# A change to a kernel

A Trainium2 kernel in Tile for eight cores. Each change is traced through the code before it is run; then its result is given, and at the end why.

## The inputs

From the reference program:

~~~python
kernel_name = 'mk_macaron_d1_jaxref_r4_e87e2b'
~~~

The reference program's inputs, by name, type and shape, before any split over the cores:

~~~text
L0_attn_x: bfloat16 [16, 512, 256]
L0_attn_Wq: bfloat16 [256, 1024]
L0_attn_bq: bfloat16 [1024]
L0_attn_Wkv: bfloat16 [256, 2048]
L0_attn_bkv: bfloat16 [2048]
L0_attn_Wo: bfloat16 [1024, 256]
L0_attn_bo: bfloat16 [256]
L0_ffn_slot_query: bfloat16 [1, 16, 256]
L0_ffn_d_Wq: bfloat16 [256, 256]
L0_ffn_d_Wk: bfloat16 [256, 256]
L0_ffn_d_Wv: bfloat16 [256, 256]
L0_ffn_d_Wo: bfloat16 [256, 256]
L0_ffn_d_bq: bfloat16 [256]
L0_ffn_d_bk: bfloat16 [256]
L0_ffn_d_bv: bfloat16 [256]
L0_ffn_d_bo: bfloat16 [256]
L0_ffn_c_Wq: bfloat16 [256, 256]
L0_ffn_c_Wk: bfloat16 [256, 256]
L0_ffn_c_Wv: bfloat16 [256, 256]
L0_ffn_c_Wo: bfloat16 [256, 256]
L0_ffn_c_bq: bfloat16 [256]
L0_ffn_c_bk: bfloat16 [256]
L0_ffn_c_bv: bfloat16 [256]
L0_ffn_c_bo: bfloat16 [256]
L0_ffn_e_ln_g: bfloat16 [16, 256]
L0_ffn_e_ln_b: bfloat16 [16, 256]
L0_ffn_e_W1: bfloat16 [16, 256, 1024]
L0_ffn_e_b1: bfloat16 [16, 1024]
L0_ffn_e_Wg: bfloat16 [16, 256, 1024]
L0_ffn_e_bg: bfloat16 [16, 1024]
L0_ffn_e_W2: bfloat16 [16, 1024, 256]
L0_ffn_e_b2: bfloat16 [16, 256]
~~~

## The kernel

This version passes the check below. Parts that the changes do not touch are left out, as marked.

~~~python
import contextlib
import numpy as np
import ml_dtypes
import concourse.bass as bass
from concourse import mybir
from concourse.replica_groups import get_cc_xor_peer_info
F32 = mybir.dt.float32
BF16 = mybir.dt.bfloat16
F16 = mybir.dt.float16
ACT = mybir.ActivationFunctionType
ALU = mybir.AluOpType
AX = mybir.AxisListType
GROUPS = [list(range(8))]
EXP_SET = "natural_log_exp_and_others"
ALL8 = ("core_a", "core_b", "hbm")
def input_shard_spec():
    spec = {"L0_attn_x": (ALL8, None, None)}
    for n, nd in (("ln_g", 2), ("ln_b", 2), ("W1", 3), ("b1", 2), ("Wg", 3), ("bg", 2), ("W2", 3), ("b2", 2)):
        spec["L0_ffn_e_" + n] = (ALL8,) + (None,) * (nd - 1)
    return spec
C_ID, C_NEG, C_BDM, C_SEL, C_FIRST = np.cumsum([0, 128, 128, 8, 16]).tolist()
C_BS, C_OBD, C_EX, C_CAUS, C_COS, C_SIN, C_END = np.cumsum([C_FIRST, 512, 128, 1024, 128, 512, 512]).tolist()
# ... lines 23 to 41 left out
class Bank:
    def __init__(self, tc):
        self.tc, self.first = tc, None
    def mm(self, out, lhsT, rhs, stop=False):
        nc = self.tc.nc
        i = nc.tensor.matmul(out, lhsT=lhsT, rhs=rhs, start=self.first is None, stop=stop, skip_group_check=True)
        if self.first is None:
            self.first = i
        else:
            self.tc.add_manual_dep(
                i.ins, self.first.ins.name,
                mybir.DependencyInfo(mybir.DependencyClass.NoSync, mybir.DependencyReason.DATA),
                reason="bank clear first",
            )
        return i
def kernel(tc, ins, outs):
    nc = tc.nc
    out = outs[0]
    I = {k[3:]: v.ap() if hasattr(v, "ap") and callable(v.ap) else v for k, v in ins.items()}
    consts_d = nc.inline_tensor(_consts(), name="consts")
    with tc.sbuf_pool(name="w", bufs=1) as W, tc.sbuf_pool(name="a", bufs=1) as A, \
            tc.sbuf_pool(name="tl", bufs=2) as TL, tc.sbuf_pool(name="t", bufs=1) as T, \
            tc.psum_pool(name="ps", bufs=2) as PS:
        def big():
            return PS.tile([128, 2, 512], F32, name="s", bufs=2)
        def otile():
            return PS.tile([128, 2, 512], F32, name="o", bufs=1)
        def gt(shape, dt=F32):
            return PS.tile(shape, dt, name="g", bufs=2)
        def bank():
            return Bank(tc)
        first = contextlib.ExitStack()
        HP = first.enter_context(tc.sbuf_pool(name="hp", bufs=1, reuse_waits="tile"))
        nc.scalar.preload_act_table_set(EXP_SET)
        x0 = [A.tile([128, 4, 256], BF16, name="x0_%d" % b) for b in range(2)]
        xd = I["attn_x"].rearrange("b (t p) d -> p b t d", p=128)
        cst = W.tile([128, C_END], BF16, name="cst")
        def load2(name, cols, eng, pool=W):
            t = pool.tile([128, 2, cols], BF16, name="w_" + name)
            eng.dma_start(out=t[:], in_=I[name].rearrange("(k p) n -> p k n", p=128))
            return t
        R_DQ, R_DV, R_DBO, R_N1 = 0, 2, 4, 6
        R_G, R_B, R_B2, R_CQ, R_CK, R_CV, R_BQ, R_BK, R_BV, R_N = (6 + np.cumsum([0, 4, 4, 4, 2, 2, 2, 8, 8, 8])).tolist()
        stg1 = A.tile([R_N1, 128], BF16, name="stg1")
        stg = A.tile([R_N - R_N1, 128], BF16, name="stg")
        cols = lambda nm: I[nm].rearrange("(r c) -> r c", c=128)
        ecols = lambda nm: I[nm].rearrange("e (r c) -> (e r) c", c=128)
        SY = nc.sync
# ... lines 90 to 92 left out
        slot = A.tile([16, 256], BF16, name="slot")
# ... lines 94 to 106 left out
        eb = W.tile([32, 128], BF16, name="eb")
# ... lines 108 to 110 left out
        eW1 = W.tile([128, 2, 2, 1024], BF16, name="eW1")
        eWg = W.tile([128, 2, 2, 1024], BF16, name="eWg")
        eW2 = W.tile([128, 2, 8, 256], BF16, name="eW2")
        SY.dma_start(out=eW1[:], in_=I["ffn_e_W1"].rearrange("e (k p) f -> p e k f", p=128))
        SY.dma_start(out=eWg[:], in_=I["ffn_e_Wg"].rearrange("e (k p) f -> p e k f", p=128))
        cbo = A.tile([128, 256], BF16, name="cbo")
# ... lines 117 to 123 left out
        wqk = W.tile([128, 2, 2, 1024], BF16, name="wqk")
        SY.dma_start(out=wqk[:, 0], in_=I["attn_Wq"].rearrange("(k p) n -> p k n", p=128))
        SY.dma_start(out=wqk[:, 1], in_=wkv[:, :, 0:1024])
        aWv = W.tile([128, 2, 1024], BF16, name="aWv")
        SY.dma_start(out=aWv[:], in_=wkv[:, :, 1024:2048])
        aWo = W.tile([128, 8, 256], BF16, name="aWo")
        SY.dma_start(out=aWo[:], in_=I["attn_Wo"].rearrange("(k p) n -> p k n", p=128))
        abo = A.tile([128, 256], BF16, name="abo")
# ... lines 132 to 142 left out
        ident16 = W.tile([128, 128], F16, name="ident16")
        ident32 = W.tile([128, 128], F32, name="ident32")
        sel32 = W.tile([128, 16], F32, name="sel32")
# ... lines 146 to 148 left out
        epst = W.tile([128, 1], F32, name="epst")
        nc.vector.memset(epst[:], 1e-5)
        onet = W.tile([128, 1], F32, name="onet")
        nc.vector.memset(onet[:], 1.0)
        mean32 = W.tile([128, 128], F32, name="mean32")
        nc.vector.memset(mean32[:], 1.0 / 256.0)
        def split(pool, name, src, hp, eng=None, **kw):
            hi = pool.tile(list(src.shape), F16, name=name + "h", **kw)
            (eng or nc.vector.tensor_copy)(out=hi[:], in_=src)
            if not hp:
                return [hi]
            lo = pool.tile(list(src.shape), F16, name=name + "l", **kw)
            nc.vector.tensor_tensor(out=lo[:], in0=src, in1=hi[:], op=ALU.subtract)
            return [hi, lo]
        def terms(a, b):
            return [(x, y) for i, x in enumerate(a) for j, y in enumerate(b) if i + j < 2]
        def rstd_of(var_ap, n, name):
            ln = TL.tile([128, n], F32, name="ln" + name)
            p = var_ap.shape[0]
            nc.scalar.activation(out=ln[0:p], in_=var_ap, func=ACT.Ln, bias=epst[0:p, :])
            rs = TL.tile([128, n], F32, name="rs" + name)
            nc.scalar.activation(out=rs[0:p], in_=ln[0:p], func=ACT.Exp, scale=-0.5)
            return rs
        def layernorm_T(x, xnT, hp, pool=TL, ps=gt):
            dt = F32 if hp else xnT[0].dtype
            xn = pool.tile([128, 4, 256], dt, name="xn%d" % hp, bufs=1)
            tl = {}
            def stats():
                st = TL.tile([128, 4, 6], F32, name="st")
                mv = tl["mv"] = TL.tile([128, 4, 2], F32, name="mv")
                for t in range(4):
                    nc.vector.bn_stats(out=st[:, t, :], in_=x[:, t, :])
                for t in range(4):
                    nc.vector.bn_aggr(out=mv[:, t, :], in_=st[:, t, :])
            def scale():
                mv = tl["mv"]
                rs = rstd_of(mv[:, :, 1], 4, "a")
                nb = TL.tile([128, 4], F32, name="nb")
                nc.vector.scalar_tensor_tensor(out=nb[:], in0=mv[:, :, 0], scalar=-1.0, in1=rs[:], op0=ALU.mult, op1=ALU.mult)
                for t in range(4):
                    if t % 2 == 0:
                        nc.scalar.activation(out=xn[:, t, :], in_=x[:, t, :], func=ACT.Identity,
                                             bias=nb[:, t:t + 1], scale=rs[:, t:t + 1])
                    else:
                        nc.vector.tensor_scalar(out=xn[:, t, :], in0=x[:, t, :], scalar1=rs[:, t:t + 1],
                                                scalar2=nb[:, t:t + 1], op0=ALU.mult, op1=ALU.add)
# ... lines 195 to 210 left out
            def stats_scale():
                stats()
                scale()
            return [(stats, scale) if hp and pool is not TL else stats_scale, turn]
        def exchange(dst, src):
            with tc.collective(replica_groups=GROUPS, shared_outs=[dst], sems=1) as cc:
                (recv,) = cc.sems
                inc = cc.remote_dma_broadcast_einops(dst, src, remote_sem=recv, rearrange="R p S f -> S p R f")
                cc.wait_inc(recv, inc, acquire=[dst])
        B2 = range(2)
        def halves(f):
            return [lambda: f(0), lambda: f(1)]
        def go(*fs):
            for f in fs:
                if isinstance(f, (list, tuple)):
                    go(*f)
                else:
                    f()
        F = {}
        def names(fs, ns):
            flat = []
            def walk(x):
                for f in x:
                    walk(f) if isinstance(f, (list, tuple)) else flat.append(f)
            walk(fs)
            F.update(zip(ns.split(), flat, strict=True))
        def order(text):
            for n in text.split():
                F[n]()
        def first_attention(x, b, xnT, hp, pool, VdL, S, ps=gt):
            np_ = 2 if hp else 1
            dAp = dA[:np_]
            mx = T.tile([128, 2], F16, name="mx", bufs=2)
            PT = [(T, pool)[n].tile([128, 4, 256], F16, name="PT%d" % n, bufs=2) for n in range(np_)]
            U = T.tile([128, 2, 128], F32, name="U", bufs=2)
            tl = {}
            attn = S["attn"] = T.tile([128, 2, 16], F32 if hp else F16, name="attn%d" % hp, bufs=2)
            def peak():
                for i in range(2):
                    sp = ps([128, 512])
                    for k in range(2):
                        nc.tensor.matmul(sp[:], lhsT=dA[0][:, k, i * 128:(i + 1) * 128], rhs=xnT[0][:, k, :],
                                         start=k == 0, stop=k == 1)
                    nc.vector.tensor_reduce(out=mx[:, i:i + 1], in_=sp[:], axis=AX.X, op=ALU.max)
# ... lines 255 to 269 left out
            def weigh(t2):
                sb_ = tl[t2] = ps([128, 512])
                bk = bank()
                for tt in range(2):
                    t = t2 * 2 + tt
                    o_ = sb_[:, tt * 256:(tt + 1) * 256]
                    for k in range(2):
                        for xp_, ap_ in terms(xnT, dAp):
                            bk.mm(o_, xp_[:, k, t * 128:(t + 1) * 128], ap_[:, k, :])
                    for i in range(2):
                        bk.mm(o_[:, i * 128:(i + 1) * 128], mx[:, i:i + 1].broadcast_to([128, 128]), negI, stop=i == 1)
            def weights(t2):
                src = tl[t2][:].rearrange("p (t c) -> p t c", t=2)
                ts_ = slice(2 * t2, 2 * t2 + 2)
                if hp:
                    P32 = pool.tile([128, 2, 256], F32, name="P32", bufs=2)
                    nc.scalar.activation(out=P32[:], in_=src, func=ACT.Exp)
                    nc.scalar.copy(out=PT[0][:, ts_], in_=P32[:])
                    nc.vector.tensor_tensor(out=PT[1][:, ts_], in0=P32[:], in1=PT[0][:, ts_], op=ALU.subtract)
                else:
                    nc.scalar.activation(out=PT[0][:, ts_], in_=src, func=ACT.Exp)
            def mix():
                op = ps([128, 2, 129])
                rr = T.tile([128, 2], F32, name="rr", bufs=2)
# ... lines 294 to 307 left out
            def gather_heads():
                ap_ = ps([128, 2, 16])
                for i in range(2):
                    nc.tensor.matmul(ap_[:, i, :], lhsT=U[:, i, :], rhs=sel32[:], start=True, stop=True)
                for i in range(2):
                    nc.vector.tensor_scalar(out=attn[:, i, :], in0=ap_[:, i, :], scalar1=bias[:, R_DV + i:R_DV + i + 1],
                                            scalar2=None, op0=ALU.add)
            return layernorm_T(x, xnT, hp, pool, ps) + [peak, values] + halves(weigh) + halves(weights) + [mix, gather_heads]
        def send_slots(S, hp, ps=gt):
# ... lines 317 to 324 left out
            o_s = T.tile([128, 8, 4], F32, name="o_s", bufs=2)
# ... lines 326 to 328 left out
            S["o_r"] = A.tile([128, 2, 8, 4], F32, name="o_r", bufs=2)
            exchange(S["o_r"][:, 0], o_s[:])
        def experts(S, hp, ps=gt):
# ... lines 332 to 334 left out
            def slot_stats():
                oo = S["o_r"]
                nc.vector.tensor_tensor(out=oo[:, 1], in0=oo[:, 0], in1=oo[:, 0], op=ALU.mult)
                stp = tl["st"] = gt([128, 2, 16])
                for k in range(2):
                    nc.tensor.matmul(stp[:].rearrange("p n (r e) -> p n r e", e=2), lhsT=mean32[:],
                                     rhs=oo[:].rearrange("p n r (k e) -> p n r k e", k=2)[:, :, :, k, :], start=k == 0, stop=k == 1)
            def slot_norm():
# ... lines 343 to 345 left out
                m2 = T.tile([128, 16], F32, name="m2")
                var = T.tile([128, 16], F32, name="var")
                lnv = T.tile([128, 16], F32, name="lnv")
                rs = T.tile([128, 16], F32, name="rsx")
                cg = T.tile([128, 8, 4], F32, name="cg")
                nc.scalar.activation(out=m2[:], in_=stp[:, 0, :], func=ACT.Square)
                nc.vector.tensor_tensor(out=var[:], in0=stp[:, 1, :], in1=m2[:], op=ALU.subtract)
                nc.scalar.activation(out=lnv[:], in_=var[:], func=ACT.Ln, bias=epst[:])
                nc.scalar.activation(out=rs[:], in_=lnv[:], func=ACT.Exp, scale=-0.5)
                spread = lambda a: a.rearrange("p (r e) -> p r e", e=2).unsqueeze(2).broadcast_to([128, 8, 2, 2])
                cgv = cg[:].rearrange("p r (k e) -> p r k e", k=2)
                nc.vector.tensor_tensor(out=cgv, in0=orv, in1=spread(stp[:, 0, :]), op=ALU.subtract)
                cgf = cg[:].rearrange("p r y -> p (r y)")
                nc.vector.tensor_tensor(out=cgf, in0=cgf, in1=flat(rep_["g"]), op=ALU.mult)
                nc.vector.tensor_tensor(out=cgv, in0=cgv, in1=spread(rs[:]), op=ALU.mult)
                hT = tl["hT"] = T.tile([128, np_, 8, 2, 2], F16, name="hT%d" % hp)
                hp_ = [hT[:, n].rearrange("p r k e -> p (r k e)") for n in range(np_)]
                if hp:
                    h32 = T.tile([128, 8, 4], F32, name="h32")
                    hf = h32[:].rearrange("p r y -> p (r y)")
                    nc.vector.tensor_tensor(out=hf, in0=cgf, in1=flat(rep_["b"]), op=ALU.add)
                    nc.vector.tensor_copy(out=hp_[0], in_=hf)
                    nc.vector.tensor_tensor(out=hp_[1], in0=hf, in1=hp_[0], op=ALU.subtract)
                else:
                    nc.vector.tensor_tensor(out=hp_[0], in0=cgf, in1=flat(rep_["b"]), op=ALU.add)
                obT = tl["obT"] = T.tile([128, 8, 4], F32, name="obT")
                nc.gpsimd.tensor_tensor(out=obT[:].rearrange("p r y -> p (r y)"), in0=o_r.rearrange("p r y -> p (r y)"),
                                        in1=flat(rep_["b2"]), op=ALU.add)
            def up():
                hT = tl["hT"]
                zp = tl["z"] = ps([128, 512 if hp else 256])
                zp = zp[:].rearrange("p (w e f n c) -> p w e f n c", w=2, e=2, f=8, n=np_)
                bk = bank()
                bk.mm(zp.rearrange("p w e f n c -> p (w e f) (n c)"), eb[:], bsel.rearrange("p (m c) -> p m c", c=16)[:, :, 0:8 * np_])
                for w, Wt in enumerate((eW1, eWg)):
                    for e in range(2):
                        for f in range(8):
                            for k in range(2):
                                bk.mm(zp[:, w, e, f], Wt[:, e, k, f * 128:(f + 1) * 128], hT[:, :, :, k, e], stop=k == 1)
            def silu():
                zp = tl["z"]
                if hp:
                    z = T.tile([128, 256], F32, name="z")
# ... lines 389 to 395 left out
                u = tl["u"] = T.tile([128, 2, 128], F32, name="u")
                uf = u[:].rearrange("p w c -> p (w c)")
                nc.scalar.activation(out=uf, in_=zf, func=ACT.Exp, scale=-1.0)
                nc.scalar.activation(out=uf, in_=uf, func=ACT.Ln, bias=onet[:])
                nc.scalar.activation(out=uf, in_=uf, func=ACT.Exp, scale=-1.0)
                tl["zf"] = zf
            def gate():
                u = tl["u"]
                uf = u[:].rearrange("p w c -> p (w c)")
                nc.vector.tensor_tensor(out=uf, in0=tl["zf"], in1=uf, op=ALU.mult)
                ug = tl["ug"] = T.tile([128, np_, 2, 8, 8], F16, name="ug%d" % hp)
                gf = [ug[:, n].rearrange("p e f c -> p (e f c)") for n in range(np_)]
                if hp:
                    ug32 = T.tile([128, 128], F32, name="ug32")
                    nc.vector.tensor_tensor(out=ug32[:], in0=u[:, 0, :], in1=u[:, 1, :], op=ALU.mult)
                    nc.vector.tensor_copy(out=gf[0], in_=ug32[:])
                    nc.vector.tensor_tensor(out=gf[1], in0=ug32[:], in1=gf[0], op=ALU.subtract)
                else:
                    nc.vector.tensor_tensor(out=gf[0], in0=u[:, 0, :], in1=u[:, 1, :], op=ALU.mult)
            def down():
                ug = tl["ug"]
# ... lines 417 to 422 left out
                y_s = T.tile([128, 8, 4], F32, name="y_s", bufs=2)
# ... lines 424 to 427 left out
                S["y_r"] = A.tile([128, 8, 4], F32, name="y_r", bufs=2)
                exchange(S["y_r"][:], y_s[:])
            return [slot_stats, slot_norm, up, silu, gate, down]
        def project_q(xnT, hp, S, ps=None):
            np_ = 2 if hp else 1
            qT = S["qT"] = [A.tile([128, 2, 512], F16, name="qT%d" % n, bufs=2) for n in range(np_)]
            qps = {}
            def mm(i):
                if ps is None and i == 0:
                    qps["t"] = otile()
                qp = qps[i] = ps([128, 512]) if ps else qps["t"][:, i, :]
                for k in range(2):
                    for n in range(np_):
                        nc.tensor.matmul(qp[:], lhsT=cWq[:, k, i * 128:(i + 1) * 128], rhs=xnT[n][:, k, :],
                                         start=k == 0 and n == 0, stop=k == 1 and n == np_ - 1)
            def add(i):
                qp = qps[i][:]
                bq = bias[:, R_CQ + i:R_CQ + i + 1]
                nc.scalar.activation(out=qT[0][:, i, :], in_=qp, func=ACT.Identity, bias=bq)
                if hp:
                    nc.vector.scalar_tensor_tensor(out=qT[1][:, i, :], in0=qp, scalar=bq, in1=qT[0][:, i, :],
                                                   op0=ALU.add, op1=ALU.subtract)
            return halves(mm) + [halves(add)]
        def second_attention(S, b, x, x_out, hp, ps=gt):
            np_ = 2 if hp else 1
            tl = {}
            def keys_values():
                yv = S["y_r"][:].rearrange("p r (k e) -> p k r e", k=2)
                oT = [T.tile([128, 2, 16], F16, name="oT%d" % n) for n in range(np_)]
                ov_ = [t[:].rearrange("p k (r e) -> p k r e", e=2) for t in oT]
                nc.vector.tensor_copy(out=ov_[0], in_=yv)
                if hp:
                    nc.vector.tensor_tensor(out=ov_[1], in0=yv, in1=ov_[0], op=ALU.subtract)
                kvp = gt([128, 2, 2, 16])
                bk = bank()
# ... lines 463 to 467 left out
                k32 = T.tile([128, 2, 16], F32 if hp else F16, name="k32_%d" % hp)
                v16 = T.tile([128, 2, 16], F16, name="v16")
                for w, r0, sc, dst in ((0, R_CK, 0.25, k32), (1, R_CV, 1.0, v16)):
                    for i in range(2):
                        nc.vector.tensor_scalar(out=dst[:, i, :], in0=kvp[:, w, i, :],
                                                scalar1=bias[:, r0 + i:r0 + i + 1], scalar2=sc, op0=ALU.add, op1=ALU.mult)
                kk = split(T, "kk", k32[:], True) if hp else [k32]
                def blocks(eng, nm, src):
                    t = T.tile([128, 2, 128], F16, name=nm)
                    eng.tensor_tensor(out=t[:].rearrange("p i (h s) -> p i h s", h=8),
                                      in0=src[:].unsqueeze(2).broadcast_to([128, 2, 8, 16]),
                                      in1=bdm.unsqueeze(1).unsqueeze(3).broadcast_to([128, 2, 8, 16]), op=ALU.mult)
                    return t
                tl["k"] = [blocks(nc.vector, "BDk%d" % n, kk[n]) for n in range(np_)]
                tl["v"] = blocks(nc.gpsimd, "BDv", v16)
            def row_max(a):
                s1 = ps([128, 512])
                for tt in range(2):
                    for i in range(2):
                        t = 2 * a + tt
                        nc.tensor.matmul(s1[:, tt * 256 + i * 128:tt * 256 + (i + 1) * 128],
                                         lhsT=S["qT"][0][:, i, t * 128:(t + 1) * 128], rhs=tl["k"][0][:, i, :],
                                         start=True, stop=True)
                mx = tl["mx", a] = T.tile([128, 32], F16, name="mxc", bufs=4)
                nc.vector.tensor_reduce(out=mx[:], in_=s1[:].rearrange("p (n s) -> p n s", s=16), axis=AX.X, op=ALU.max)
            def max_T(a):
                mp = gt([32, 128], F16)
                nc.tensor.transpose(mp[:], tl["mx", a][:], ident16[:])
                mT = tl["mT", a] = T.tile([32, 128], F16, name="mT", bufs=4)
                nc.vector.tensor_copy(out=mT[:], in_=mp[:])
            def values_out():
                vop = gt([128, 2, 256])
                for i in range(2):
                    nc.tensor.matmul(vop[:, i, :], lhsT=tl["v"][:, i, :], rhs=cWo[:, i, :], start=True, stop=True)
                VO = tl["VO"] = T.tile([128, 2, 256], F16, name="VO", bufs=2)
                nc.vector.scalar_tensor_tensor(out=VO[:], in0=vop[:], scalar=0.5, in1=cbo[:].unsqueeze(1).broadcast_to([128, 2, 256]),
                                               op0=ALU.mult, op1=ALU.add)
            def probs(a):
                P = tl["P", a] = T.tile([128, 2, 256], F16, name="PTc", bufs=4)
                s2 = ps([128, 2, 256])
                bk = bank()
                for i in range(2):
                    for bd_, q_ in terms(tl["k"], S["qT"]):
                        bk.mm(s2[:, i, :], bd_[:, i, :], q_[:, i, 256 * a:256 * a + 256])
                for i in range(2):
                    for tt in range(2):
                        bk.mm(s2[:, i, tt * 128:(tt + 1) * 128], expd[0:32, tt, i, :], tl["mT", a][:], stop=True)
                nc.scalar.activation(out=P[:], in_=s2[:], func=ACT.Exp)
            def normalise(a):
                P = tl["P", a]
                lp = ps([128, 2, 256])
                nc.tensor.matmul(lp[:], lhsT=onesBD, rhs=P[:], start=True, stop=True)
                lnl = T.tile([128, 2, 256], F32, name="lnl", bufs=2)
                nc.scalar.activation(out=lnl[:], in_=lp[:], func=ACT.Ln)
                rl = T.tile([128, 2, 256], F16, name="rl", bufs=2)
                nc.scalar.activation(out=rl[:], in_=lnl[:], func=ACT.Exp, scale=-1.0)
                nc.vector.tensor_tensor(out=P[:], in0=P[:], in1=rl[:], op=ALU.mult)
            def finish(a):
                xp = ps([128, 512])
                bk = bank()
                for i in range(2):
                    for tt in range(2):
                        bk.mm(xp[:, tt * 256:(tt + 1) * 256], tl["P", a][:, i, tt * 128:(tt + 1) * 128], tl["VO"][:, i, :], stop=i == 1)
                sl = slice(2 * a, 2 * a + 2)
                nc.vector.tensor_tensor(out=x_out[:, sl, :], in0=xp[:].rearrange("p (t d) -> p t d", t=2),
                                        in1=x[:, sl, :], op=ALU.add)
            return [keys_values, halves(row_max), halves(max_T), values_out, halves(probs), halves(normalise), halves(finish)]
        def alt(shape, dt=F32):
            t = big()
            n = int(np.prod(shape[1:]))
            v = t[:].rearrange("p a c -> p (a c)")
            if dt != F32:
                v = v.bitcast(dt)
            v = v[:, 0:n]
            return v if len(shape) == 2 else v.rearrange("p (a c) -> p a c", a=shape[1])
        x1 = [A.tile([128, 4, 256], F32, name="x1_%d" % b) for b in B2]
# ... lines 544 to 547 left out
        slotT = HP.tile([128, 2, 16], BF16, name="slotT")
# ... lines 549 to 553 left out
        dWkT = HP.tile([128, 2, 256], BF16, name="dWkT")
        nc.vector.tensor_copy(out=dWkT[:], in_=wps[:])
        bias = W.tile([128, R_N], F32, name="bias")
# ... lines 557 to 564 left out
        qT16 = HP.tile([128, 2, 16], F32, name="qT16")
        for i in range(2):
            nc.vector.tensor_scalar(out=qT16[:, i, :], in0=qps[:, i, :], scalar1=bias[:, R_DQ + i:R_DQ + i + 1],
                                    scalar2=0.25, op0=ALU.add, op1=ALU.mult)
        BDq = HP.tile([128, 2, 128], F32, name="BDq")
        for i in range(2):
            nc.vector.tensor_tensor(
                out=BDq[:, i, :].rearrange("p (h s) -> p h s", h=8),
                in0=qT16[:, i, :].unsqueeze(1).broadcast_to([128, 8, 16]),
                in1=bdm.unsqueeze(2).broadcast_to([128, 8, 16]), op=ALU.mult)
        BDq2 = split(HP, "BDq", BDq[:], True)
        aps = gt([128, 2, 256])
# ... lines 577 to 582 left out
        Vd = [W.tile([128, 4, 2, 129], F16, name="Vd%d" % b) for b in B2]
        VdL = [HP.tile([128, 4, 2, 128], F16, name="VdL%d" % b) for b in B2]
        for b in B2:
            nc.gpsimd.memset(Vd[b][:, :, :, 128:129].rearrange("p t i o -> p (t i o)"), 1.0)
        dcT = W.tile([128, 8, 2, 2], F32, name="dcT")
        for k in range(2):
            nc.gpsimd.tensor_scalar(
                out=dcT[:, :, k], in0=slotT[:, k, :].rearrange("p (r e) -> p r e", e=2),
                scalar1=bias[:, R_DBO + k:R_DBO + k + 1], scalar2=None, op0=ALU.add)
        bps = gt([128, R_N - R_N1], BF16)
        nc.tensor.transpose(bps[:], stg[:], ident[0:R_N - R_N1, 0:R_N - R_N1])
        nc.vector.tensor_copy(out=bias[:, R_N1:R_N], in_=bps[:])
        biasP = W.tile([128, 2], F32, name="biasP")
# ... lines 596 to 598 left out
        wqkP = W.tile([128, 2, 2, 128], BF16, name="wqkP")
        def permute():
            for h in range(2):
                nc.gpsimd.tensor_copy(
                    out=wqkP[:].rearrange("p w k (a b j) -> p (w k) a b j", a=2, b=2)[:, :, :, h, :],
                    in_=wqk[:, :, :, 0:128].rearrange("p w k (a b j) -> p (w k) a b j", a=2, b=2)[:, :, :, 1 - h, :])
        rep_ = {}
        for nm, r0 in (("g", R_G), ("b", R_B), ("b2", R_B2)):
            rep_[nm] = W.tile([128, 8, 2, 2], F32, name="rep" + nm)
            for k in range(2):
                nc.gpsimd.tensor_copy(out=rep_[nm][:, :, k],
                                      in_=bias[:, r0 + k:r0 + 4:2].unsqueeze(1).broadcast_to([128, 8, 2]))
        nc.gpsimd.tensor_scalar(out=cbo[:], in0=cbo[:], scalar1=1.0 / 32.0, scalar2=None, op0=ALU.mult)
        xnT = [[A.tile([128, 2, 512], F16, name="xnT%d" % n, bufs=2) for n in range(2)] for b in B2]
        d0 = first_attention(x0[0], 0, xnT[0], True, HP, VdL[0], S1[0])
        d1 = first_attention(x0[1], 1, xnT[1], True, HP, VdL[1], S1[1], alt)
        def ot(shape):
            return otile()[:].rearrange("p a c -> p (a c)")[:, 0:shape[1]]
# ... lines 617 to 619 left out
        q1 = project_q(xnT[1], True, S1[1])
        s0 = lambda: send_slots(S1[0], True)
        s1 = lambda: send_slots(S1[1], True, alt)
        THREE = {mybir.EngineType.PE, mybir.EngineType.DVE, mybir.EngineType.Activation, mybir.EngineType.Pool}
        xn1T = [A.tile([128, 2, 512], BF16, name="xn1T%d" % b) for b in B2]
        n0, n1 = (layernorm_T(x1[b], [xn1T[b]], False) for b in B2)
        names(d0, "la0 lb0 t0 p0 v0 w00 w01 x00 x01 m0 h0")
        names(d1, "la1 lb1 t1 p1 v1 w10 w11 x10 x11 m1 h1")
        names([s0, s1, permute], "s0 s1 pm")
        for b, (e, c, q, n) in enumerate(((e0, c0, q0, n0), (e1, c1, q1, n1))):
            names([e, c, q, n], " ".join(x + str(b) for x in "st no up si ga do kv ra rb ma mb vo pa pb na nb fa fb qa qb qc qd ns nt".split()))
        order("la0 lb0 t0")
        with tc.manual_schedule(engines=THREE):
            order("""p0 w00 w01 la1 x00 x01 pm v0 lb1 m0 h0 s0 t1 qa0 qb0 st0 no0 p1 up0 si0 ga0 v1 do0 w10 qc0 qd0 w11
                kv0 ra0 rb0 ma0 mb0 x10 x11 pa0 pb0 na0 vo0 nb0 fa0 fb0 ns0 m1 qa1 qb1 nt0 h1 s1 qc1 qd1""")
        first.close()
        x2 = [A.tile([128, 4, 256], F32, name="x2_%d" % b) for b in B2]
        Rall = [A.tile([128, 8, 2, 4], F32, name="Rall%d" % b) for b in B2]
        xn2T = [[A.tile([128, 2, 512], F16, name="xnT0", bufs=2)] for b in B2]
        x3 = [A.tile([128, 4, 256], BF16, name="x0_%d" % b) for b in B2]
        S2 = [{}, {}]
        OFF = [0, 512, 896, 1152, 1280]
        def qk_project(b, c, w, qk):
            pp = gt([128, 512])
            for k in range(2):
                nc.tensor.matmul(pp[:], lhsT=wqk[:, w, k, bass.ds(128 * c, 128)], rhs=xn1T[b][:, k, :], start=k == 0, stop=k == 1)
            nc.scalar.activation(out=qk[:, w, :], in_=pp[:], func=ACT.Identity, bias=bias[:, bass.ds((R_BQ, R_BK)[w] + c, 1)])
        def swap_halves(qs, qk):
            for h in range(4):
                g = h ^ 1
                nc.sync.dma_start(out=qs[32 * h:32 * h + 32], in_=qk[32 * g:32 * g + 32])
        def rotate(qr, qk, qs, after=None):
            for t, cs in ((qk, cosT), (qs, sinT)):
                i = nc.vector.tensor_tensor(out=t[:], in0=t[:], in1=cs.unsqueeze(1).broadcast_to([128, 2, 512]), op=ALU.mult)
                if after is not None:
                    tc.add_manual_dep(i.ins, after.ins.name,
                                      mybir.DependencyInfo(mybir.DependencyClass.NoSync, mybir.DependencyReason.DATA),
                                      reason="rotation order")
            nc.vector.tensor_tensor(out=qr[:], in0=qk[:], in1=qs[:], op=ALU.add)
        def v_project(Va, b, t, hf, ps=gt):
            vp = ps([128, 512])
            for k in range(2):
                nc.tensor.matmul(vp[:], lhsT=xn1T[b][:, k, t * 128:(t + 1) * 128],
                                 rhs=aWv[:, k, 512 * hf:512 * hf + 512], start=k == 0, stop=k == 1)
            nc.vector.tensor_copy(out=Va[:, t, 8 * hf:8 * hf + 8, 0:64], in_=vp[:].rearrange("p (h d) -> p h d", h=8))
        def to_OT(dst, c, Os):
            tp = gt([128, 512], BF16)
            for i in range(4):
                nc.tensor.transpose(tp[:, i * 128:(i + 1) * 128], Os[:, i].rearrange("p h d -> p (h d)"), ident)
            nc.vector.tensor_scalar(out=dst, in0=tp[:], scalar1=bias[:, bass.ds(R_BV + c, 1)], scalar2=None, op0=ALU.add)
        def add_bias(b):
            nc.gpsimd.tensor_tensor(out=x1[b][:], in0=x1[b][:], in1=abo[:].unsqueeze(1).broadcast_to([128, 4, 256]), op=ALU.add)
        def out_begin(OT, cs):
            xp = big()
            bks = [bank(), bank()]
            out_more(OT, cs, xp, bks)
            return xp, bks
        def out_more(OT, cs, xp, bks):
            for t in range(4):
                for c in cs:
                    bks[t // 2].mm(xp[:, t // 2, (t % 2) * 256:(t % 2) * 256 + 256], OT[:, c, t * 128:(t + 1) * 128], aWo[:, c, :],
                                   stop=c == 7)
        def out_end(b, xp):
            for t2 in range(2):
                sl = slice(2 * t2, 2 * t2 + 2)
                nc.vector.tensor_tensor(out=x2[b][:, sl, :], in0=xp[:, t2, :].rearrange("p (t d) -> p t d", t=2),
                                        in1=x1[b][:, sl, :], op=ALU.add)
        def count_safe(b):
            R_ = Rall[b][:].rearrange("p c h i -> p (c h i)")
            hi_ok = TL.tile([128, 64], F32, name="hi_ok", bufs=1)
            nc.vector.tensor_scalar(out=hi_ok[:], in0=R_, scalar1=1e25, scalar2=None, op0=ALU.is_le)
            ok = TL.tile([128, 64], F32, name="ok", bufs=1)
            nc.vector.scalar_tensor_tensor(out=ok[:], in0=R_, scalar=1e-25, in1=hi_ok[:], op0=ALU.is_ge, op1=ALU.mult)
            okc = TL.tile([128, 2], F32, name="okc", bufs=1)
            nc.vector.tensor_reduce(out=okc[:, 0:1], in_=ok[:], axis=AX.X, op=ALU.min)
            nc.vector.memset(okc[:, 1:2], 1.0)
            okp = gt([128, 1])
            nc.tensor.matmul(okp[0:1, :], lhsT=okc[:, 0:1], rhs=okc[:, 1:2], start=True, stop=True)
            oki = TL.tile([1, 1], mybir.dt.int32, name="oki", bufs=2)
            nc.vector.tensor_copy(out=oki[:], in_=okp[0:1, :])
            return oki
        def with_max(b, oki, OT):
            n_ok = nc.values_load(oki[0:1, 0:1], min_val=0, max_val=128)
            with tc.If(n_ok < 128, preferred_fallthrough_block=False):
                with tc.sbuf_pool(name="tb%d" % b, bufs=1) as TB:
                    Vb = TB.tile([128, 4, 128], BF16, name="Vb")
                    qk = TB.tile([128, 2, 512], BF16, name="qkb")
                    qs = TB.tile([128, 2, 512], BF16, name="qsb")
                    qr = TB.tile([128, 2, 512], BF16, name="qrb")
                    Os = TB.tile([128, 4, 2, 64], BF16, name="Osb")
                    with tc.For_i(0, 8, 1) as c:
                        vp = gt([128, 512])
                        for t in range(4):
                            for k in range(2):
                                nc.tensor.matmul(vp[:, t * 128:(t + 1) * 128], lhsT=xn1T[b][:, k, t * 128:(t + 1) * 128],
                                                 rhs=aWv[:, k, bass.ds(128 * c, 128)], start=k == 0, stop=k == 1)
                        nc.vector.tensor_copy(out=Vb[:].rearrange("p t d -> p (t d)"), in_=vp[:])
                        for w in range(2):
                            qk_project(b, c, w, qk)
                        swap_halves(qs, qk)
                        rotate(qr, qk, qs)
                        for i in range(4):
                            for hh in range(2):
                                hs = slice(64 * hh, 64 * hh + 64)
                                sp = gt([128, 512])
                                nc.tensor.matmul(sp[:], lhsT=qr[hs, 0, i * 128:(i + 1) * 128], rhs=qr[hs, 1, :], start=True, stop=True)
                                sm = TB.tile([128, 512], F32, name="sm")
                                nc.vector.tensor_copy(out=sm[:], in_=sp[:])
                                nc.gpsimd.affine_select(out=sm[:], in_=sm[:], pattern=[[-1, 512]], compare_op=ALU.is_ge,
                                                        fill=-3.0e38, base=128 * i, channel_multiplier=1)
                                nm = TB.tile([128, 1], F32, name="nm")
                                nc.vector.tensor_reduce(out=nm[:], in_=sm[:], axis=AX.X, op=ALU.max)
                                nc.vector.tensor_scalar(out=sm[:], in0=sm[:], scalar1=nm[:], scalar2=None, op0=ALU.subtract)
                                ls = TB.tile([128, 1], F32, name="ls")
                                nc.scalar.activation(out=sm[:], in_=sm[:], func=ACT.Exp, scale=0.125, accum_out=ls[:])
                                lr = TB.tile([128, 1], F32, name="lr")
                                nc.vector.reciprocal(out=lr[:], in_=ls[:])
                                pn = TB.tile([128, 512], BF16, name="pn")
                                nc.vector.tensor_scalar(out=pn[:], in0=sm[:], scalar1=lr[:], scalar2=None, op0=ALU.mult)
                                tp = gt([128, 512], BF16)
                                for j in range(i + 1):
                                    nc.tensor.transpose(tp[:, j * 128:(j + 1) * 128], pn[:, j * 128:(j + 1) * 128], ident)
                                pt = TB.tile([128, 512], BF16, name="pt")
                                nc.vector.tensor_copy(out=pt[:, 0:128 * (i + 1)], in_=tp[:, 0:128 * (i + 1)])
                                op = gt([128, 64])
                                for j in range(i + 1):
                                    nc.tensor.matmul(op[:], lhsT=pt[:, j * 128:(j + 1) * 128], rhs=Vb[:, j, 64 * hh:64 * hh + 64],
                                                     start=j == 0, stop=j == i)
                                nc.vector.tensor_copy(out=Os[:, i, hh, :], in_=op[:])
                        to_OT(OT[:, bass.ds(c, 1), :].rearrange("p o t -> p (o t)"), c, Os)
                    xp, _ = out_begin(OT, range(8))
                    out_end(b, xp)
        od = out.rearrange("(r b) (t p) d -> b r p t d", b=2, p=128)
        pieces = ((0, 2), (2, 4))
        def gather(b, every):
            with tc.collective(replica_groups=GROUPS, shared_outs=[every[:]], sems=len(pieces), stream="gather",
                               alternate_barrier_sems=True) as cc:
                for arm in tc.SwitchCoreId([mybir.EngineType.Pool], n=128):
                    me = arm.logical % 8
                    if me == 0:
                        cc.wait_entry_barrier(synchronizes=[every[:]])
                    for (t0, t1), sem in zip(pieces, cc.sems):
                        dst = every[:, :, t0 * 256:t1 * 256]
                        if me == 0:
                            total = sum(bin(get_cc_xor_peer_info(arm.logical + r, r).peer_dma_mask).count("1") for r in range(1, 8))
                            cc.wait_inc(sem, total, acquire=[dst])
                        else:
                            to = get_cc_xor_peer_info(arm.logical, me)
                            cc.remote_dma(dst[:, me, :], x3[b][:, t0:t1, :].rearrange("p t d -> p (t d)"), remote_sem=sem,
                                          pid=to.peer_pid, routing_id=to.peer_routing_id, dma_engine_mask=to.peer_dma_mask)
        def store(b, every):
            ev = every[:].rearrange("p r (t d) -> p r t d", d=256)
            for arm in tc.SwitchCoreId([mybir.EngineType.SP], n=128):
                if arm.logical % 8 == 0:
                    for t0, t1 in pieces:
                        nc.sync.dma_start(out=od[b, 0, :, t0:t1], in_=x3[b][:, t0:t1, :])
                        for t in range(t0, t1):
                            nc.sync.dma_start(out=od[b, 1:8, :, t].rearrange("r p d -> p r d"), in_=ev[:, 1:8, t])
        with tc.sbuf_pool(name="ta", bufs=2, reuse_waits="tile") as TA:
            Va = [TA.tile([128, 4, 16, 65], BF16, name="Va%d" % b, bufs=1) for b in B2]
            OTs = {}
            U_ = [(b, c) for b in range(2) for c in range(8)]
            st = {}
            def proj(u, w):
                if u < 16:
                    if w == 0:
                        st["qk", u] = TA.tile([128, 2, 512], BF16, name="qk", bufs=4)
                    qk_project(*U_[u], w, st["qk", u])
                    if w == 1:
                        st["qs", u] = TA.tile([128, 2, 512], BF16, name="qs", bufs=3)
                        swap_halves(st["qs", u], st["qk", u])
            def proj_first():
                qk = st["qk", 0] = TA.tile([128, 2, 512], BF16, name="qk", bufs=4)
                qs = st["qs", 0] = TA.tile([128, 2, 512], BF16, name="qs", bufs=3)
                qr = st["qr", 0] = TA.tile([128, 2, 512], BF16, name="qr", bufs=3)
                for w in range(2):
                    qk_project(0, 0, w, qk)
                    pp = alt([128, 512])
                    for k in range(2):
                        nc.tensor.matmul(pp, lhsT=wqkP[:, w, k, :], rhs=xn1T[0][:, k, :], start=k == 0, stop=k == 1)
                    nc.vector.scalar_tensor_tensor(out=qs[:, w, :], in0=pp, scalar=biasP[:, w:w + 1], in1=sinT, op0=ALU.add, op1=ALU.mult)
                for w in range(2):
                    nc.vector.tensor_tensor(out=qk[:, w, :], in0=qk[:, w, :], in1=cosT, op=ALU.mult)
                nc.vector.tensor_tensor(out=qr[:], in0=qk[:], in1=qs[:], op=ALU.add)
            def rot(u):
                if u < 16:
                    st["qr", u] = TA.tile([128, 2, 512], BF16, name="qr", bufs=3)
                    rotate(st["qr", u], st.pop(("qk", u)), st.pop(("qs", u)), st.get("last"))
            def scores(u, js):
                if u >= 16:
                    return
                if js[0] == 0:
                    st["P", u] = TA.tile([128, 2, 1280], BF16, name="P")
                P, qr = st["P", u], st["qr", u]
                sp = big()
                o = 0
                for j in js:
                    n = 512 - 128 * j
                    for hh in range(2):
                        st["last"] = nc.tensor.matmul(sp[:, hh, o:o + n], lhsT=qr[64 * hh:64 * hh + 64, 1, j * 128:(j + 1) * 128],
                                         rhs=qr[64 * hh:64 * hh + 64, 0, j * 128:512], start=True, stop=True)
                    o += n
                nc.scalar.activation(out=P[:, :, OFF[js[0]]:OFF[js[-1] + 1]], in_=sp[:, :, 0:o], func=ACT.Exp, scale=0.125)
            def mask(u, j):
                if u < 16:
                    eng = nc.vector if u == 15 else nc.gpsimd
                    step = OFF[j + 1] - OFF[j]
                    if OFF[j] + 2 * step <= 1280:
                        v = st["P", u][:, :, OFF[j]:OFF[j] + 2 * step].rearrange("p h (a c) -> p h a c", a=2)[:, :, :, 0:128]
                        eng.tensor_tensor(out=v, in0=v, in1=causal.unsqueeze(1).unsqueeze(1).broadcast_to([128, 2, 2, 128]),
                                                op=ALU.mult)
                    else:
                        for jj in (j, j + 1):
                            v = st["P", u][:, :, OFF[jj]:OFF[jj] + 128]
                            eng.tensor_tensor(out=v, in0=v, in1=causal.unsqueeze(1).broadcast_to([128, 2, 128]), op=ALU.mult)
            def pv(u, i0, i1):
                if not 0 <= u < 16:
# ... lines 837 to 842 left out
                for i in range(i0, i1):
                    for hh in range(2):
                        for j in range(i + 1):
                            st["bk", u][hh].mm(op[:, hh, 65 * i:65 * i + 65], P[:, hh, OFF[j] + (i - j) * 128:OFF[j] + (i - j + 1) * 128],
                                               Va[b][:, j, 2 * c + hh, :], stop=j == i)
                if i1 == 4:
                    ov = op[:, :, 0:260].rearrange("p h (i c) -> p h i c", c=65)
                    nc.vector.reciprocal(out=Rall[b][:, c], in_=ov[:, :, :, 64])
                    Os = st["Os", u] = TA.tile([128, 4, 2, 64], BF16, name="Os")
                    nc.vector.tensor_tensor(out=Os[:].rearrange("p i h d -> p h i d"), in0=ov[:, :, :, 0:64],
                                            in1=Rall[b][:, c].unsqueeze(3).broadcast_to([128, 2, 4, 64]), op=ALU.mult)
            def tr(u):
                if 0 <= u < 16:
                    b, c = U_[u]
                    if c == 0:
                        OTs[b] = TA.tile([128, 8, 512], BF16, name="OT", bufs=1)
                    to_OT(OTs[b][:, c, :], c, st.pop(("Os", u)))
            vs = [(b, t, hf) for b in B2 for hf in range(2) for t in range(4)]
            def vstep(k=1, ps=gt):
                for _ in range(k):
                    if vs:
                        v_project(Va[vs[0][0]], *vs.pop(0), ps)
            for b in B2:
                nc.vector.memset(Va[b][:, :, :, 64:65].rearrange("p t i o -> p (t i o)"), 1.0)
            call = lambda f, *a: lambda: f(*a)
            names([proj_first, call(add_bias, 0), call(add_bias, 1)], "pf0 ab0 ab1")
            for i in range(16):
                names([vstep], "vs%d" % i)
            for u in range(1, 16):
                names([call(proj, u, 0), call(proj, u, 1), call(rot, u)], "P%da P%db R%d" % (u, u, u))
            for u in range(16):
# ... lines 874 to 876 left out
            with tc.manual_schedule(engines=THREE):
                order("""ab0 pf0 P1a P1b P2a st1 no1 S0a P2b vs0 S0b R1 up1 si1 vs1 vs2 ga1 P3a P3b S0c S1a M0a M0b vs3 do1 R2
                V0a S1b M1a S1c V0b P4a P4b M1b S2a S2b kv1 vs4 P5a M2a ra1 V1a R3 S2c P5b P6a rb1 ma1 V1b S3a vs5 R4
                mb1 S3b M2b pa1 vo1 S3c R5 pb1 T0 M3a na1 V2a V2b nb1 P6b vs6 S4a fa1 T2 T1 fb1 S4b P7a S4c P7b M3b
                ns1 vs7 V3a M4a V3b M4b nt1 ab1""")
            d0, d1 = (first_attention(x2[b], b, xn2T[b], False, TL, None, S2[b], ps) for b, ps in enumerate((gt, alt)))
            e0, e1 = (experts(S2[b], False, ps) for b, ps in enumerate((gt, alt)))
            q0, q1 = (project_q(xn2T[b], False, S2[b], ps) for b, ps in enumerate((gt, None)))
            c0, c1 = (second_attention(S2[b], b, x2[b], x3[b], False, ps) for b, ps in enumerate((gt, alt)))
            for b, (d, e, c, q) in enumerate(((d0, e0, c0, q0), (d1, e1, c1, q1))):
                names([d, call(send_slots, S2[b], False)], " ".join(x % b for x in "l%d t%d p%d v%d w%d0 w%d1 x%d0 x%d1 m%d h%d s%d".split()))
                names([e, c, q], " ".join(x + str(b) for x in "st no up si ga do kv ra rb ma mb vo pa pb na nb fa fb qa qb qc qd".split()))
            for b, x in enumerate("yo"):
                names([lambda b=b: st.update({("xp", b): out_begin(OTs[b], range(4))}), lambda b=b: out_end(b, st["xp", b][0]),
                       lambda b=b: st.update({("oki", b): count_safe(b)}), lambda b=b: with_max(b, st["oki", b], OTs[b])],
                      "%sb %se %sc %sw" % (x, x, x, x))
                for c in range(4, 8):
                    names([lambda b=b, c=c: out_more(OTs[b], (c,), *st["xp", b])], "%s%d" % (x, c))
            with tc.manual_schedule(engines=THREE):
                order("""S5a P8a R6 S5b M5a V4a P8b S5c M5b V4b T3 vs8 S6a P9a R7 S6b M6a V5a P9b S6c M6b V5b T4 vs9 S7a P10a
                R8 S7b M7a V6a P10b S7c M7b V6b T5 vs10 S8a P11a R9 S8b M8a V7a P11b S8c M8b V7b T6 vs11 S9a P12a R10
                S9b M9a V8a P12b S9c M9b V8b T7 yc yb y4 y5 y6 y7 ye vs12""")
            order("yw")
            with tc.manual_schedule(engines=THREE):
                order("""S10a R11 S10b T8 P13a S10c V9a P13b M10a M10b l0 vs13 P14a V9b S11a S11b t0 R12 V10a S11c M11a M11b
                V10b P14b vs14 S12a P15a P15b R13 S12b S12c vs15 V11a T9 V11b S13a M12a v0 S13b R14 p0 S13c V12a M12b
                V12b T10 M13a S14a w00 x00 S14b w01 x01 S14c R15 T11 V13a M13b V13b S15a m0 M14a S15b T12 V14a S15c
                M14b V14b T13 h0 M15a M15b ob V15a s0 V15b o4 T14 T15 o5 st0 oc o6 o7 no0 oe""")
            order("ow")
        with tc.sbuf_pool(name="ev", bufs=1, reuse_waits="tile") as EV:
            every = [EV.tile([128, 8, 1024], BF16, name="every%d" % b) for b in B2]
            names([call(gather, 0, every[0]), call(store, 0, every[0])], "G0 Z0")
            with tc.manual_schedule(engines=THREE):
                order("""qb0 qd0 up0 si0 l1 qa0 ga0 t1 do0 p1 qc0 v1 kv0 w10 w11 ra0 x10 x11 qa1 m1 qb1 h1 s1 rb0 ma0 mb0 st1
                no1 pa0 pb0 up1 qc1 vo0 si1 ga1 na0 do1 nb0 kv1 fa0 qd1 ra1 rb1 ma1 vo1 mb1 pa1 pb1 na1 fb0 G0 Z0 nb1
                fa1 fb1""")
            gather(1, every[1])
            store(1, every[1])
~~~

## The check

Each version is built for the chip and then run in the instruction-level simulator with its race detector on. The run must end, and the outputs must be finite and agree with the reference within bounds. A version can fail by a data race, a semaphore race, a deadlock, NaN or inf, wrong values, a read of memory that it has not written, or a refusal by the build. The simulator fills memory that was never written with NaN and refuses most reads of bytes that still belong to an earlier tile. Tile gives a tile its slot at its first write; tiles of one tag take their slots in the order in which the code first writes them, while other ready work may be reordered; a deadlock over slots is found when the kernel is built.

## Change 1, to the kernel above

~~~diff
--- before.py
+++ after.py
@@ -723,19 +723,19 @@
                                 hs = slice(64 * hh, 64 * hh + 64)
                                 sp = gt([128, 512])
                                 nc.tensor.matmul(sp[:], lhsT=qr[hs, 0, i * 128:(i + 1) * 128], rhs=qr[hs, 1, :], start=True, stop=True)
-                                sm = TB.tile([128, 512], F32, name="sm")
-                                nc.vector.tensor_copy(out=sm[:], in_=sp[:])
-                                nc.gpsimd.affine_select(out=sm[:], in_=sm[:], pattern=[[-1, 512]], compare_op=ALU.is_ge,
+                                sm = qs[:].rearrange("p w t -> p (w t)").bitcast(F32)
+                                nc.vector.tensor_copy(out=sm, in_=sp[:])
+                                nc.gpsimd.affine_select(out=sm, in_=sm, pattern=[[-1, 512]], compare_op=ALU.is_ge,
                                                         fill=-3.0e38, base=128 * i, channel_multiplier=1)
                                 nm = TB.tile([128, 1], F32, name="nm")
-                                nc.vector.tensor_reduce(out=nm[:], in_=sm[:], axis=AX.X, op=ALU.max)
-                                nc.vector.tensor_scalar(out=sm[:], in0=sm[:], scalar1=nm[:], scalar2=None, op0=ALU.subtract)
+                                nc.vector.tensor_reduce(out=nm[:], in_=sm, axis=AX.X, op=ALU.max)
+                                nc.vector.tensor_scalar(out=sm, in0=sm, scalar1=nm[:], scalar2=None, op0=ALU.subtract)
                                 ls = TB.tile([128, 1], F32, name="ls")
-                                nc.scalar.activation(out=sm[:], in_=sm[:], func=ACT.Exp, scale=0.125, accum_out=ls[:])
+                                nc.scalar.activation(out=sm, in_=sm, func=ACT.Exp, scale=0.125, accum_out=ls[:])
                                 lr = TB.tile([128, 1], F32, name="lr")
                                 nc.vector.reciprocal(out=lr[:], in_=ls[:])
-                                pn = TB.tile([128, 512], BF16, name="pn")
-                                nc.vector.tensor_scalar(out=pn[:], in0=sm[:], scalar1=lr[:], scalar2=None, op0=ALU.mult)
+                                pn = qk[:, 0, :]
+                                nc.vector.tensor_scalar(out=pn, in0=sm, scalar1=lr[:], scalar2=None, op0=ALU.mult)
                                 tp = gt([128, 512], BF16)
                                 for j in range(i + 1):
                                     nc.tensor.transpose(tp[:, j * 128:(j + 1) * 128], pn[:, j * 128:(j + 1) * 128], ident)
@@ -855,7 +855,7 @@
                 if 0 <= u < 16:
                     b, c = U_[u]
                     if c == 0:
-                        OTs[b] = TA.tile([128, 8, 512], BF16, name="OT", bufs=1)
+                        OTs[b] = TA.tile([128, 8, 512], BF16, name="OT", bufs=2)
                     to_OT(OTs[b][:, c, :], c, st.pop(("Os", u)))
             vs = [(b, t, hf) for b in B2 for hf in range(2) for t in range(4)]
             def vstep(k=1, ps=gt):
@@ -893,22 +893,22 @@
                 for c in range(4, 8):
                     names([lambda b=b, c=c: out_more(OTs[b], (c,), *st["xp", b])], "%s%d" % (x, c))
             with tc.manual_schedule(engines=THREE):
-                order("""S5a P8a R6 S5b M5a V4a P8b S5c M5b V4b T3 vs8 S6a P9a R7 S6b M6a V5a P9b S6c M6b V5b T4 vs9 S7a P10a
-                R8 S7b M7a V6a P10b S7c M7b V6b T5 vs10 S8a P11a R9 S8b M8a V7a P11b S8c M8b V7b T6 vs11 S9a P12a R10
-                S9b M9a V8a P12b S9c M9b V8b T7 yc yb y4 y5 y6 y7 ye vs12""")
+                order("""S5a S5b S5c R6 V4a V4b M5a S6a S6b S6c T3 P8a R7 P8b P9a V5a M5b V5b T4 S7a S7b vs8 R8 M6a V6a P9b
+                M6b V6b P10a P10b M7a S7c T5 S8a M7b P11a R9 S8b T6 R10 V7a V7b M8a S8c P11b yb S9a vs9 vs10 S9b M9a
+                R11 y4 P12a S9c M8b P12b y5 vs11 M9b S10a V8a T7 V8b P13a y6 y7 S10b M10a yc P13b ye V9a V9b S10c
+                S11a T8 T9""")
             order("yw")
             with tc.manual_schedule(engines=THREE):
-                order("""S10a R11 S10b T8 P13a S10c V9a P13b M10a M10b l0 vs13 P14a V9b S11a S11b t0 R12 V10a S11c M11a M11b
-                V10b P14b vs14 S12a P15a P15b R13 S12b S12c vs15 V11a T9 V11b S13a M12a v0 S13b R14 p0 S13c V12a M12b
-                V12b T10 M13a S14a w00 x00 S14b w01 x01 S14c R15 T11 V13a M13b V13b S15a m0 M14a S15b T12 V14a S15c
-                M14b V14b T13 h0 M15a M15b ob V15a s0 V15b o4 T14 T15 o5 st0 oc o6 o7 no0 oe""")
+                order("""S11b R12 V10a M10b P14a vs12 M11a V10b vs13 S11c S12a P14b R13 S12b T10 P15a P15b M12a l0 vs14 vs15
+                M11b V11a S12c V11b M12b S13a t0 S13b R14 V12a M13a V12b v0 S13c M13b p0 S14a S14b T11 w00 R15 w01
+                x00 x01 V13a S14c V13b S15a T12 M14a m0 S15b V14a M14b M15a S15c M15b V14b h0 T13 ob s0 V15a V15b o4
+                T14 T15 qa0 st0 qc0 o5 oc no0 o6 o7 oe""")
             order("ow")
         with tc.sbuf_pool(name="ev", bufs=1, reuse_waits="tile") as EV:
             every = [EV.tile([128, 8, 1024], BF16, name="every%d" % b) for b in B2]
             names([call(gather, 0, every[0]), call(store, 0, every[0])], "G0 Z0")
             with tc.manual_schedule(engines=THREE):
-                order("""qb0 qd0 up0 si0 l1 qa0 ga0 t1 do0 p1 qc0 v1 kv0 w10 w11 ra0 x10 x11 qa1 m1 qb1 h1 s1 rb0 ma0 mb0 st1
-                no1 pa0 pb0 up1 qc1 vo0 si1 ga1 na0 do1 nb0 kv1 fa0 qd1 ra1 rb1 ma1 vo1 mb1 pa1 pb1 na1 fb0 G0 Z0 nb1
-                fa1 fb1""")
+                order("""up0 l1 si0 t1 ga0 qb0 p1 do0 v1 w10 x10 w11 x11 kv0 m1 qa1 qb1 qd0 h1 s1 ra0 st1 qc1 qd1 no1 vo0 rb0
+                up1 si1 ma0 ga1 mb0 pa0 do1 pb0 na0 kv1 nb0 fa0 ra1 rb1 fb0 G0 Z0 ma1 mb1 pa1 pb1 vo1 na1 nb1 fa1 fb1""")
             gather(1, every[1])
             store(1, every[1])
~~~

### Trace

1. The diff, hunk by hunk.
   - `with_max`: `sm` (F32, 512 wide) becomes a view of `qs`, and `pn` becomes `qk[:, 0, :]`. Two TB tiles go.
   - `tr`: tag "OT" goes from one slot to two.
   - Order before `yw`: S, P, R, M, V, T and y steps are interleaved anew. `yb` moves early, T8, T9 and S11a are among the steps that move in, and `vs12` moves out.
   - Order before `ow`: rearranged; `qa0` and `qc0` come in.
   - Last order: `qa0` and `qc0` leave, `qb0`…`qd0` are spread, and G0 Z0 move ahead of `ma1`.

2. Aliases in `with_max`. `qs` is [128,2,512] BF16, so 2048 bytes per partition, which equals 512 F32. `rotate` reads `qs` last in `in0=qk[:], in1=qs[:]`, into `qr`. The scores read only `qr`. Could `sm` or `pn` destroy something still needed? For i=0, hh=0, `tensor_copy(out=sm...)` comes after that add. For i=3, hh=1 the pair is dead until the next c, where `qk_project` and `swap_halves` rewrite it after the loop back edge. `pn` is transposed before the following trip writes it again, and that is a tracked WAR on one tile. The operands are SBUF views of legal dtype, and GpSimd touches only SBUF. This place is sound.

3. Space. OT adds 8192 bytes, and TB gives back 2048 + 1024, so the peak inside the If grows by about 5120. The visible TA tiles become 16640 + 8192 + 6144 + 6144 + 10240 + 2048 + 16384 = 65792 bytes. W and T have tiles in omitted lines, so no total can be formed. It stays a residual risk.

4. OT across `yw`. T8 and T9 now write OTs[1] before `yw` may write OTs[0]. With one slot, T8 would wait on an accessor behind it; `bufs=2` separates them. `yb` needs T0–T3 (done), y4 T4, y5 T5, y6 T6, and y7 follows T7. `yc` follows V7b, so all eight Rall columns exist.

5. Do any V read an unmasked or unwritten P? The lines naming S, M, V and T (874–876) are omitted. From the old order, Ma follows Sb, Mb follows Sc, Va follows Ma and Vb follows Mb. First trip: M5a after S5b, V5a after M5a, M5b, V5b. Middle: `M8a S8c … M8b … V8a T7 V8b`; `M9a … S9c … M9b … V9a V9b`; `V10a M10b … V10b`. Last: `S15b … M15a S15c M15b … V15a V15b`. All hold.

6. Va writers. `vs` runs vs8–11 for batch 1 heads 0–7 and vs12–15 for heads 8–15. V8a stands after vs11, and V12a after vs15. Nothing is read early.

7. P slots, two of them. S6a follows V4b, S7a follows V5b, S8a V6b, S9a V7b, S11a V9b, S12a V10b, S13a V11b, S14a V12b, S15a V13b. The exception is `S10a V8a T7 V8b`: P10 is first written while P8 still has readers ahead. Is that a cycle? The first write is the ScalarE Exp. It waits for V8b, which is on PE. PE issues the S10a matmuls into "s", then V8a, T7 and V8b. These need M8a and M8b, vs8–11 evacuations on VectorE, and a "g" slot for T7 (earlier holders vs11, P12b, whose evacuations precede). No ScalarE instruction behind S10a's Exp feeds V8b.

8. The "s" tag at that moment. `xp` from `yb` holds one of two slots until `ye`, so S9a, S9b, S9c, S10a and S10b share the other. S10b stands after V8b, when S10a's Exp can drain its tile. V8's accumulator tile is made in omitted lines 837–842. If it came from "s", PE would be stuck; the printed `otile` tag "o" exists separately, but its use there is not shown, and no finding can rest on it.

9. qk, qs, qr and Os slots. qr has three: R8 needs S5c, R9 S6c, R10 S7c, R11 S8c, R12 S9c, R13 S10c, R14 S11c, R15 S12c, all earlier. qs has three: at P11b R9 and R10 are past; at P14b only 13 and 14 are outstanding. Each R follows both its projections. Os has two: V7b follows T5, V9b T7, V11b T9, V13b T11, V15b T13. The counts fit.

10. "g" slots before `ow`. `w00 R15 w01 x00 x01` holds both slots with no third "g" user between. `qa0 st0 qc0 o5 oc no0`: qp and stp fill both, qc0 frees qp, `okp` takes it, and no0 frees stp. `ob` holds "s", with no later S until `oe`. T8–T11 precede `ob`, T12 precedes o4, T13 o5, T14 o6, T15 o7. No stall.

11. "g" in the last order. up0's z is released by ga0, then qb0 holds one slot to qd0. do0, kv0 each need the other; the old order likewise ran do0 with qa0 holding a slot, and the printed `kvp` is kv0's single "g" tile. `s1` comes after qd0. stp of batch 1 is held from st1 to no1 with only ScalarE adds between. `project_q(1)` uses otile from qa1 to qd1, with no other visible "o" user there.

12. Single-buffer T tiles. no1 rewrites hT0 and obT after up0 and do0. kv1 rewrites BDk0 and BDv after ra0, rb0, pa0, pb0 and vo0. si1 rewrites u after ga0; ga1 rewrites ug after do0. qT: qc0 precedes qc1, matching creation order. Every old reader stands first.

13. Gather. G0 needs x3[0], complete after fa0 and fb0, both ahead. The exchanges from s1 and do1 come earlier on every core. After G0 no Pool work of kv1 remains, since its `blocks(nc.gpsimd...)` is issued before. Z0 reads what the collective acquires. Closed by the acquire on `dst`.

14. Weighing. No printed line gives a race or a value change. The riskiest access is S10a's early P10 write. It closes because V8a and V8b precede S10b on PE and depend on no later ScalarE work, provided pv uses "o". The 5 KiB growth cannot be summed; the removal of `sm` and `pn`, already counted in it, only offsets part of the 8192 bytes that OT adds. A pass is forecast, with a slot deadlock or a space refusal as the remaining ways to fail.

Verdict before the run: it passes the check (chance of passing: 77 in 100).

### Result

The version passed the check.

## Why change 1 passed

A near version deadlocked:

~~~text
concourse.bass_interp.DeadlockException: Deadlock detected!
Tile OT_2083 (needed by I-2089, InstTensorScalarPtr from kernel.py::669) is waiting for a slot of tag 'OT' (without tag= or offset=, a tile's tag is its name) of pool 'ta' (bufs=1); all of that tag's slots are held by OT_1435.
Tile g_2132 (needed by I-2111, BassTileConditionalBlock from kernel.py::703) is waiting for a slot of tag 'g' (without tag= or offset=, a tile's tag is its name) of pool 'ps' (bufs=2); all of that tag's slots are held by g_2084, g_2090.
If the tiles on a line above must be live at the same time, raise bufs= for their tag or give some of them another tag.
[cut]
~~~

From that version to this one (the hunks that bear on the fault; one other is left out):

~~~diff
--- before.py
+++ after.py
@@ -856,5 +856,5 @@
                     b, c = U_[u]
                     if c == 0:
-                        OTs[b] = TA.tile([128, 8, 512], BF16, name="OT", bufs=1)
+                        OTs[b] = TA.tile([128, 8, 512], BF16, name="OT", bufs=2)
                     to_OT(OTs[b][:, c, :], c, st.pop(("Os", u)))
             vs = [(b, t, hf) for b in B2 for hf in range(2) for t in range(4)]
~~~

The change moves `T8 T9` in front of `order("yw")`. Step `tr` then takes a second tile of tag "OT" for batch 1, because `if c == 0` holds at u = 8. Meanwhile `with_max` may still write the first tile through `to_OT(OT[:, bass.ds(c, 1), :]...)` and read it in `out_begin(OT, range(8))`. So both tiles are live across the conditional block. `bufs=2` gives each its own slot, and no tile waits for a release that lies behind the block.

The near version has `bufs=1` there. Its message says "Tile OT_2083 ... waiting for a slot of tag 'OT' ... held by OT_1435". Only `tr` makes a tile of this tag, once per batch, so OT_1435 is batch 0's tile and OT_2083 is the one T8 takes. The second line has the conditional block waiting for a "g" tile while g_2084 and g_2090 hold both slots. Those are likely the PSUM tiles `to_OT` takes in T8 and T9, whose evacuations sit behind the missing OT slot. The ring is then: T8 needs OT, OT's release needs the block, and the block needs "g". That deadlock is found at build, so no program exists.

The aliases of `sm` and `pn` are sound: `rotate` has finished with `qs` and `qk`, and only `qr` is read afterwards.

On a chip. No chip run of this version is shown, and a pass in the simulator leaves that open.

The trace in hindsight. The forecast was right. Step 4 decided it: "With one slot, T8 would wait on an accessor behind it", which the near run's message bears out. It left the second half of the ring, the two held "g" tiles, unnamed.

Step 8 is incomplete rather than disproved: it rested on left-out lines for the V accumulator's tag, as did step 5 for what the S, M and V names call. Step 14 named S10a's P10 write as the riskiest access; the near run, which differs in OT's `bufs` and in one hunk that is not shown, points to OT instead.

Recounted: 65792 bytes and a growth of 8192 − 3072 = 5120 hold. The pass settles the space doubt of step 3 and the slot doubt of step 8 for the build.

To carry over. When a reordering writes the next tile of a tag before a conditional block that still uses the previous one, check that the tag has a slot for each, and that PSUM tiles queued behind the missing slot are not ones the block itself needs.
